# A change to a kernel

A Trainium2 kernel in raw Bass. Each change is traced through the code before it is run; then its result is given, and at the end why.

## The inputs

From the reference program:

~~~python
kernel_name = 'mk_adaln_d1_jaxref_r8_e801e7'
~~~

The reference program's inputs, by name, type and shape:

~~~text
L0_attn_x: float32 [16, 256, 128]
L0_attn_W_qkv: float32 [128, 384]
L0_attn_b_qkv: float32 [384]
L0_attn_W_out: float32 [128, 128]
L0_attn_b_out: float32 [128]
L0_ffn_weight: float32 [128, 128]
L0_ffn_bias: float32 [128]
L0_c: float32 [16, 128]
L0_wmod: float32 [128, 768]
~~~

## The kernel

This version passes the check below. Parts that the changes do not touch are left out, as marked.

~~~python
from contextlib import ExitStack
import concourse.bass as bass
from concourse import mybir
F32 = mybir.dt.float32
F32R = mybir.dt.float32r
FP8 = mybir.dt.float8e4
ALU = mybir.AluOpType
ACT = mybir.ActivationFunctionType
AX_X = mybir.AxisListType.X
P = 128
NB = 16
T = 256
QT = T // P
E = 128
H = 16
D = E // H
# ... lines 17 to 21 left out
LN_EPS = 1e-5
HALF = H // 2
QUAD = 4 * D
ROWS1 = 62
ROWS2 = 64
LEAD = 20
RING = 4
MODB_RING = 4
P1_BANKS = 3
P2_BANKS = 2
FIRST = 2
# ... lines 33 to 39 stand in the diff
        def ps(name, shape):
            return ctx.enter_context(nc.psum_tensor(name, shape, F32))
        def sem(name):
            return ctx.enter_context(nc.semaphore(name))
# ... lines 44 to 49 stand in the diff
        bout_bc = sb("bout_bc", [P, E])
        bffn_bc = sb("bffn_bc", [P, E])
        bv_bc = sb("bv_bc", [P, E])
        attn_bias = sb("attn_bias", [P, E])
        c_sb = sb("c_sb", [NB, E])
        c_exp = sb("c_exp", [NB, E])
        c_den = sb("c_den", [NB, E])
        c_sig = sb("c_sig", [NB, E])
        c_silu = sb("c_silu", [NB, E])
        cT = sb("cT", [P, NB])
        shiftT = sb("shiftT", [P, NB])
        scaleT = sb("scaleT", [P, NB])
        mod_rows = sb("mod_rows", [NB, 4, E])
# ... lines 63 to 67 left out
        wf_d = sb("wf_d", [P, E])
        wfT = sb("wfT", [P, E])
        ones_bc = sb("ones_bc", [P, P])
        x_all = sb("x_all", [P, NB, QT, E])
# ... lines 72 to 74 left out
        ve1 = sb("ve1", [P, 2, QT])
        minus_half = sb("minus_half", [P, QT])
        rstd1 = sb("rstd1", [P, 2, QT])
        xhat = sb("xhat", [P, 2, QT, E])
        hT = sb("hT", [P, 3, T])
        qk_full_sb = sb("qk_full_sb", [P, 2, T])
        qk_parts = sb("qk_parts", [P, 2, 2, 2, T], F32R)
        q_rows = sb("q_rows", [P, RING, HALF, T], F32R)
        k_rows = sb("k_rows", [P, RING, HALF, T], F32R)
        v_aug = sb("v_aug", [P, 2, QT * (H // 2), 3, 2 * D])
        neg_max = sb("neg_max", [P, 2, QT, 2, 4])
# ... lines 86 to 94 stand in the diff
        o_norm = sb("o_norm", [P, QT, E])
        onT = sb("onT", [P, T])
        modb = sb("modb", [P, MODB_RING, 4, E])
        wout_b = sb("wout_b", [P, 2, E])
        bias_b = sb("bias_b", [P, E])
        x_res = sb("x_res", [P, 2, QT, E])
        x1 = sb("x1", [P, QT, E])
        st2 = sb("st2", [P, QT, 6])
        mv2 = sb("mv2", [P, QT, 2])
        nm2 = sb("nm2", [P, QT])
        ve2 = sb("ve2", [P, QT])
# ... lines 106 to 114 left out
        hdT = sb("hdT", [P, T])
# ... lines 116 to 120 left out
        ps_p2 = ps("ps_p2", [P, P2_BANKS, 512])
        ps_o = ps("ps_o", [P, 512])
        ps_post = ps("ps_post", [P, 512])[:, 0:T]
        ps_pre = ps("ps_pre", [P, 512])[:, 0:T]
        c_loaded = sem("c_loaded")
        wmod_loaded = sem("wmod_loaded")
        wqkv_loaded = sem("wqkv_loaded")
# ... lines 128 to 131 left out
        rows_filled = [sem(f"rows_filled{i}") for i in range(RING)]
        cexp_ready = sem("cexp_ready")
        dve_setup = sem("dve_setup")
# ... lines 135 to 138 left out
        rows_full = sem("rows_full")
        modT_ready = sem("modT_ready")
        rows_ready = sem("rows_ready")
        rows_stored = sem("rows_stored")
        wfd_ready = sem("wfd_ready")
        bv_ready = sem("bv_ready")
        const_full = sem("const_full")
        const_ready = sem("const_ready")
        pads_ready = sem("pads_ready")
        minus_half_ready = sem("minus_half_ready")
        x_in = [sem("x0_in"), sem("x1_in"), sem("x2_x3_in"), sem("x_rest_in")]
        modb_in = [sem(f"modb_in{i}") for i in range(MODB_RING)]
        st1_done = sem("st1_done")
        rstd1_ready = sem("rstd1_ready")
        aggregated1 = sem("aggregated1")
        stats1_ready = sem("stats1_ready")
        xhat_ready = sem("xhat_ready")
        xT_full = sem("xT_full")
        hT_saved = sem("hT_saved")
        q_full = sem("q_full")
# ... lines 159 to 164 stand in the diff
        parts_stored = [sem("q_parts_stored"), sem("k_parts_stored")]
        laid_out = [sem(f"laid_out{i}") for i in range(RING)]
        v_full = sem("v_full")
        v_saved = sem("v_saved")
        p1_full = sem("p1_full")
        max_done = sem("max_done")
        max_high = sem("max_high")
        max_split = sem("max_split")
        maxT_full = sem("maxT_full")
        maxT_saved = sem("maxT_saved")
        max_placed = [sem("max_placed0"), sem("max_placed1")]
        p2_full = sem("p2_full")
# ... lines 177 to 208 left out
        def wait(eng, *needs):
            for s, n in needs:
                if n > 0:
                    eng.wait_ge(s, n)
        def has(b):
            return 0 <= b < NB
        def at1(b, s):
            return divmod(16 * b + s + LEAD, 16)
        def has1(b, s):
            return has(at1(b, s)[0])
        STEPS = range(-2, NB + 2)
# ... lines 220 to 223 left out
        def in_steps(c):
            return FIRST <= c < NB
        def modb_ready(b):
            return (modb_in[b % MODB_RING], 16 * (b // MODB_RING + 1))
        def centre2(eng, b):
            wait(eng, (rstd2_ready, b + 1))
            for n in range(QT):
                ins = eng.tensor_scalar(xh2[:, n, :], x1[:, n, :], nm2[:, n:n + 1], rstd2[:, n:n + 1],
                                        ALU.add, ALU.mult)
            ins.then_inc(norm2_steps, 1)
        def modulate2(eng, b):
            wait(eng, (norm2_steps, 2 * b + 1))
            eng.tensor_tensor(xm2[:, :, :], xh2[:, :, :],
                              modb[:, b % MODB_RING, 2:3, :].to_broadcast([P, QT, E]), ALU.mult
                              ).then_inc(norm2_steps, 1)
            wait(eng, (norm2_steps, 2 * b + 2))
            eng.tensor_tensor(h2[:, :, :], xm2[:, :, :],
                              modb[:, b % MODB_RING, 1:2, :].to_broadcast([P, QT, E]), ALU.add
                              ).then_inc(h2_ready, 1)
        def quantise(eng, b):
            blocks = lambda t: t[:, :, :].rearrange("p t (k n) -> p (t k) n", n=BLK)
            wait(eng, (scales_ready, b + 1), (hdT_full, b))
            eng.tensor_tensor(blocks(hq), blocks(h2), rs64[:, :].unsqueeze(2).to_broadcast([P, NBLK, BLK]),
                              ALU.mult, saturate=False).then_inc(hq_ready, 1)
            wait(eng, (hq_ready, b + 1))
            eng.tensor_tensor(blocks(hd), blocks(hq), sc64[:, :].unsqueeze(2).to_broadcast([P, NBLK, BLK]),
                              ALU.mult).then_inc(hd_ready, 1)
        def scale_x(eng, c):
            for n in range(QT):
# ... lines 253 to 258 stand in the diff
            sp.dma_start(c_sb[:, :], cond).then_inc(c_loaded, 16)
            sp.dma_start(x_all[:, 0:1, :, :], x_tok[:, 0:1]).then_inc(x_in[0], 16)
# ... lines 261 to 267 stand in the diff
            for dst, src in ((bout_bc, b_out), (bffn_bc, b_ffn)):
# ... lines 269 to 296 stand in the diff
                    sp.dma_start(q_rows[64 * r + ROWS1:64 * r + ROWS2, b % RING, 4 * half:4 * half + 4, :].bitcast(F32),
                                 maxT[8 * r:8 * r + 8, half, :].bitcast(F32)).then_inc(max_placed[half], 16)
            def load_modb(b):
                was = b - MODB_RING + 1
                wait(sp, (h2_ready, was), (wf_b_ready, was), (bffn_b_ready, was))
                sp.dma_start(modb[:, b % MODB_RING, :, :].rearrange("p a n -> p (a n)"),
                             mod_rows_dram[b:b + 1, :].to_broadcast([P, 4 * E])).then_inc(modb_in[b % MODB_RING], 16)
            def store(b):
# ... lines 305 to 321 stand in the diff
                    sp.wait_ge(rows_stored, 16)
                    load_modb(0)
                if has(b + 1) and b >= 0:
                    load_modb(b + 1)
                if has(b + 1):
                    place_max(b + 1, 0)
# ... lines 328 to 337 stand in the diff
        @block.gpsimd
        def _(pool):
            pool.memset(ident[:, :], 0.0).then_inc(ident_zero, 1)
            pool.wait_ge(ident_zero, 1)
            pool.affine_select(out=ident[:, :], in_=ident[:, :], compare_op=ALU.not_equal, fill=1.0, base=0,
                               pattern=[[-1, P]], channel_multiplier=1).then_inc(ident_ready, 1)
            pool.memset(minus_half[:, :], -0.5).then_inc(minus_half_ready, 1)
            pool.wait_ge(ident_ready, 1)
            pool.tensor_copy(ident_r[:, :], ident[:, :]).then_inc(ident_r_ready, 1)
            def fill_k(slot):
                pool.memset(k_rows[:, slot, :, :].bitcast(F32), 1.0).then_inc(rows_filled[slot], 1)
            def split_max(b, half):
# ... lines 350 to 352 left out
                pool.tensor_tensor(max_parts[:, :, :, 1, :], neg_max[:, half, :, :, :],
                                   max_parts[:, :, :, 0, :].bitcast(F32), ALU.subtract).then_inc(max_split, 1)
# ... lines 355 to 362 left out
            def low_part(c, kind, saved):
                wait(pool, (saved, 2 * (c - FIRST) + 2))
                pool.tensor_tensor(qk_parts[:, c % 2, kind, 1, :], qk_full_sb[:, kind, :],
                                   qk_parts[:, c % 2, kind, 0, :].bitcast(F32), ALU.subtract).then_inc(low_ready, 1)
# ... lines 367 to 369 left out
            def ffn_weights(b):
                wait(pool, (f_full, b), (x1b_ready, b))
                pool.tensor_tensor(wf_b[:, :], wfT[:, :], modb[:, b % MODB_RING, 3, :], ALU.mult
                                   ).then_inc(wf_b_ready, 1)
                pool.tensor_tensor(bffn_b[:, :], bffn_bc[:, :], modb[:, b % MODB_RING, 3, :], ALU.mult
                                   ).then_inc(bffn_b_ready, 1)
            def residual2(b):
                wait(pool, (bffn_b_ready, b + 1), (out_ready, b))
                pool.tensor_tensor(x1b[:, :, :], x1[:, :, :], bffn_b[:, :].unsqueeze(1).to_broadcast([P, QT, E]),
                                   ALU.add).then_inc(x1b_ready, 1)
            def attn_weights(b):
                wait(pool, modb_ready(b), (y_full, b - 1))
                pool.tensor_tensor(wout_b[:, b % 2, :], wout_sc[:, :], modb[:, b % MODB_RING, 0, :], ALU.mult
                                   ).then_inc(wout_b_ready, 1)
                pool.tensor_tensor(bias_b[:, :], attn_bias[:, :], modb[:, b % MODB_RING, 0, :], ALU.mult
                                   ).then_inc(bias_b_ready, 1)
                wait(pool, (bias_b_ready, b + 1), x_ready(b), (x1_ready, b - 1))
                pool.tensor_tensor(x_res[:, b % 2, :, :], x_all[:, b, :, :],
                                   bias_b[:, :].unsqueeze(1).to_broadcast([P, QT, E]), ALU.add
# ... lines 389 to 392 left out
            pool.memset(v_aug[:, :, :, 0:3:2, D:2 * D], 1.0)
            pool.memset(v_aug[:, :, :, 1, :], 0.0).then_inc(pads_ready, 1)
            for slot in range(1, RING):
                fill_k(slot)
            for b in STEPS:
                c = b + 3
                if b == 0:
                    pool.wait_ge(const_ready, 1)
                if has(b - 2):
                    if b - 2 != NB - 1:
                        quantise(pool, b - 2)
                    residual2(b - 2)
                if has(b + 1):
# ... lines 406 to 410 left out
                if has(b):
                    attn_weights(b)
                if has(b - 1):
                    ffn_weights(b - 1)
                if in_steps(c):
                    low_part(c, 1, k_saved)
                if has(b + 1):
                    split_max(b + 1, 1)
                if has(b - 1):
                    invert_deviation(b - 1)
                    if b != NB:
                        centre2(pool, b - 1)
                        modulate2(pool, b - 1)
        @block.scalar
        def _(act):
            def fill(rows, slot, scale, bias):
                act.activation(rows[:, slot, :, :], ident[:, 0:1].to_broadcast([P, HALF * T]).rearrange(
                    "p (i t) -> p i t", i=HALF), ACT.Copy, scale=scale, bias=bias).then_inc(rows_filled[slot], 1)
            act.wait_ge(c_loaded, 16)
            act.activation(c_exp[:, :], c_sb[:, :], ACT.Exp, scale=-1.0).then_inc(cexp_ready, 1)
            act.dma_start(x_all[:, 1:2, :, :], x_tok[:, 1:2]).then_inc(x_in[1], 16)
# ... lines 432 to 439 stand in the diff
                               bias=shiftT[:, c:c + 1]).then_inc(hT_saved, 1)
            def first_qk(c, kind, full):
                wait(act, (full, c + 1))
                act.activation(qk_parts[:, c % 2, kind, 0, :], ps_p2[:, kind, 0:T], ACT.Identity,
# ... lines 444 to 450 stand in the diff
                               ).then_inc(saved, 1)
            def save_v(b):
                wait(act, (v_full, b + 1), (pv_done, 4 * (b - 1)))
                act.activation(v_aug[:, b % 2, :, 0:3:2, 0:D],
                               ps_pre[:, :].rearrange("p (n r d) -> p n r d", r=2, d=D), ACT.Copy
                               ).then_inc(v_saved, 1)
            def save_maxT(b, half):
                wait(act, (maxT_full, 2 * b + half + 1), (max_placed[half], 32 * b))
                act.activation(maxT[:, half, :], ps_pre[0:16, 0:T], ACT.Copy).then_inc(maxT_saved, 1)
            def exponentials(b, u):
                v = u // 4
                needs = [(p2_full, 16 * b + u + 1)]
                if u % 4 == 0:
                    needs.append((pv_done, 4 * b + v - 1))
                wait(act, *needs)
                act.activation(probs[:, v % 2, u % 4, :], ps_p2[:, (16 * b + u) % P2_BANKS, :], ACT.Exp).then_inc(exp_done, 1)
            def save(b, full, reader, dst, src, saved, per=1):
                wait(act, (full, per * (b + 1)), (reader, b))
                act.activation(dst, src, ACT.Copy).then_inc(saved, 1)
# ... lines 470 to 479 stand in the diff
                c = b + 3
                for s in range(16):
                    if has(b):
                        exponentials(b, s)
                    if s == 1 and has(b - 1):
                        save(b - 1, pv_done, o_full, oT[:, :], ps_o[:, :], oT_saved, 4)
                    if s == 3 and in_steps(c):
                        save_hT(c)
                    if s == 3 and has(b - 2):
                        save(b - 2, hdT_full, f_full, hdT[:, :], ps_post[:, :], hdT_saved)
                    if s == 5 and in_steps(c):
                        save_qk(c, 0, q_full, q_saved)
                    if s == 7 and has(b + 1):
                        save_maxT(b + 1, 0)
                    if s == 7 and has(b - 1):
# ... lines 495 to 501 stand in the diff
        @block.vector
        def _(dve):
            done = [0]
            def step(ins):
                done[0] += 1
                ins.then_inc(dve_setup, 1)
                return done[0]
            dve.wait_ge(cexp_ready, 1)
            n = step(dve.tensor_scalar(c_den[:, :], c_exp[:, :], 1.0, None, ALU.add))
            dve.wait_ge(dve_setup, n)
            n = step(dve.reciprocal(c_sig[:, :], c_den[:, :]))
            dve.wait_ge(dve_setup, n)
            dve.tensor_tensor(c_silu[:, :], c_sb[:, :], c_sig[:, :], ALU.mult).then_inc(silu_ready, 1)
            def finish_stats(mv, nm, ve, aggregated, value):
                wait(dve, (aggregated, value))
                dve.tensor_scalar(nm[:, :], mv[:, :, 0], -1.0, None, ALU.mult)
                return dve.tensor_scalar(ve[:, :], mv[:, :, 1], LN_EPS, None, ALU.add)
            def stats1(c):
                wait(dve, x_ready(c))
                for n in range(QT):
                    ins = dve.bn_stats(st1[:, n, :], x_all[:, c, n, :])
                ins.then_inc(st1_done, 1)
            def aggregate1(c):
                wait(dve, (st1_done, c + 1), (xhat_ready, c - 1))
                for n in range(QT):
                    ins = dve.bn_aggr(mv1[:, n, :], st1[:, n, :])
                ins.then_inc(aggregated1, 1)
                finish_stats(mv1, nm1[:, c % 2], ve1[:, c % 2], aggregated1, c + 1).then_inc(stats1_ready, 1)
            def first_low_part(c, kind):
                wait(dve, (first_high, 2 * c + kind + 1))
                dve.scalar_tensor_tensor(qk_parts[:, c % 2, kind, 1, :], ps_p2[:, kind, 0:T],
                                         bqkv_col[:, kind:kind + 1], qk_parts[:, c % 2, kind, 0, :].bitcast(F32),
                                         ALU.add, ALU.subtract).then_inc(first_low, 1)
            stats1(0)
# ... lines 536 to 570 stand in the diff
            spread = lambda t: t[:, :].unsqueeze(2).to_broadcast([P, E // BLK, BLK])
            n = step(dve.tensor_reduce(wf_amax[:, :], wblk(wf_sb), AX_X, ALU.max, apply_absolute_value=True))
            dve.wait_ge(dve_setup, n)
            n = step(dve.tensor_scalar(wf_sc[:, :], wf_amax[:, :], SUB / FP6_MAX, SUB * SCALE_FLOOR, ALU.mult, ALU.max))
            dve.wait_ge(dve_setup, n)
            n = step(dve.reciprocal(wf_rs[:, :], wf_sc[:, :]))
            dve.wait_ge(dve_setup, n)
# ... lines 578 to 590 stand in the diff
                if s % HALF == 0:
                    needs.append((max_split, 2 * (b - 1) + half + 1))
                wait(dve, *needs)
                dve.tensor_reduce(neg_max[:, half, :, r, j],
                                  ps_p1[:, (16 * b + s) % P1_BANKS, :].rearrange("p (q k) -> p q k", q=QT), AX_X,
                                  ALU.max, negate=True).then_inc(max_done, 1)
            def heads_out(t):
                return t.rearrange("p (t h c) -> p t h c", t=QT, c=2 * D)
            def invert(b):
                wait(dve, (o_full, b + 1))
                dve.reciprocal(inv_den[:, :, :], heads_out(ps_o[:, :])[:, :, :, D]).then_inc(den_ready, 1)
            def normalise(b):
                wait(dve, (den_ready, b + 1), (onT_full, b))
                dve.tensor_tensor(o_norm[:, :, :].rearrange("p t (h d) -> p (t h) d", d=D),
                                  ps_o[:, :].rearrange("p (n c) -> p n c", c=2 * D)[:, :, 0:D],
                                  inv_den[:, :, :].rearrange("p t h -> p (t h)").unsqueeze(2)
                                  .to_broadcast([P, QT * H, D]), ALU.mult).then_inc(o_ready, 1)
            def residual1(b):
                wait(dve, (y_full, b + 1), (x_res_ready, b + 1), (x1b_ready, b))
                dve.tensor_tensor(x1[:, :, :], ps_post[:, :].rearrange("p (t e) -> p t e", t=QT),
                                  x_res[:, b % 2, :, :], ALU.add).then_inc(x1_ready, 1)
# ... lines 612 to 625 left out
            def block_scale(b):
                wait(dve, (amax_ready, b + 1))
                dve.tensor_scalar(sc64[:, :], amax[:, :], SUB / FP6_MAX, SUB * SCALE_FLOOR, ALU.mult, ALU.max
# ... lines 629 to 632 left out
            def finish(b):
                wait(dve, (f_full, b + 1), (x1b_ready, b + 1), (out_stored, 16 * b))
                dve.tensor_tensor(out_sb[:, :, :], ps_post[:, :].rearrange("p (t e) -> p t e", t=QT),
                                  x1b[:, :, :], ALU.add).then_inc(out_ready, 1)
            for b in STEPS:
                for s in range(16):
                    if has1(b, s):
                        maxima(*at1(b, s))
                    if s == 0 and has(b - 2):
                        block_max(b - 2)
                        block_scale(b - 2)
                        block_inverse(b - 2)
                        if b - 2 == NB - 1:
                            quantise(dve, b - 2)
                    if s == 4 and has(b - 1):
                        invert(b - 1)
                        normalise(b - 1)
                    if s == 6 and has(b - 2):
                        finish(b - 2)
                    if s == 13 and in_steps(b + 5):
# ... lines 653 to 663 stand in the diff
                        stats2(b - 1)
                        if b == NB:
                            centre2(dve, b - 1)
                            modulate2(dve, b - 1)
        @block.tensor
        def _(pe):
            pe.wait_ge(ident_ready, 1)
            pe.wait_ge(silu_ready, 1)
            pe.transpose(ps_pre[:, 0:NB], c_silu[:, :], ident[0:NB, 0:NB]).then_inc(cT_full, 1)
            pe.wait_ge(cT_ready, 1)
            pe.wait_ge(wmod_loaded, 16)
            for n in range(2):
                ins = pe.matmul(ps_post[:, n * NB:(n + 1) * NB], wmod_sb[:, n * E:(n + 1) * E], cT[:, :],
                                start=True, stop=True)
            ins.then_inc(mod_full, 1)
            def before_scores1(b, s):
                wait(pe, (max_done, 16 * b + s + 1 - P1_BANKS))
                if s == 0:
                    wait(pe, (laid_out[b % RING], 96 * (b // RING + 1)))
            def scores1(b, s, t):
                h = HEAD[s]
                r, i, slot = h % 2, h // 2, b % RING
                ins = pe.matmul(ps_p1[:, (16 * b + s) % P1_BANKS, t * T:(t + 1) * T],
                                q_rows[64 * r:64 * r + ROWS1, slot, i, t * P:(t + 1) * P],
                                k_rows[64 * r:64 * r + ROWS1, slot, i, :], start=True, stop=True)
                if t == QT - 1:
                    ins.then_inc(p1_full, 1)
            def before_scores2(b, u):
                wait(pe, (exp_done, 16 * b + u + 1 - P2_BANKS))
                if u % HALF == 0:
                    wait(pe, (max_placed[u // HALF], 32 * (b + 1)))
            def scores2(b, u, t):
                h = HEAD[u]
                r, i, slot = h % 2, h // 2, b % RING
                ins = pe.matmul(ps_p2[:, (16 * b + u) % P2_BANKS, t * T:(t + 1) * T],
                                k_rows[64 * r:64 * r + ROWS2, slot, i, t * P:(t + 1) * P],
                                q_rows[64 * r:64 * r + ROWS2, slot, i, :], start=True, stop=True)
                if t == QT - 1:
                    ins.then_inc(p2_full, 1)
            def values(b, v, tiles=range(QT)):
                half, r = v // 2, v % 2
                wait(pe, (exp_done, 16 * b + 4 * v + 4))
                if v == 0:
                    wait(pe, (v_saved, b + 1), (o_ready, b))
                for t in tiles:
                    for j in range(4):
                        at = v_aug[:, b % 2, t * (H // 2) + 4 * half + j, :, :].rearrange("p c d -> p (c d)")
                        ins = pe.matmul(ps_o[32 * j:32 * j + 32, half * T:(half + 1) * T],
                                        at[:, 2 * D * r:2 * D * r + 32], probs[:, v % 2, j, t * T:(t + 1) * T],
                                        start=(r == 0 and t == 0), stop=(r == 1 and t == QT - 1))
                if t == QT - 1:
                    ins.then_inc(pv_done, 1)
            def transpose_x(c, *before):
                wait(pe, (xhat_ready, c + 1), *before)
                for n in range(QT):
                    ins = pe.transpose(ps_pre[:, n * P:(n + 1) * P], xhat[:, c % 2, n, :], ident[:, :])
                ins.then_inc(xT_full, 1)
            def project_v(c, *before):
                wait(pe, (hT_saved, c + 1), *before)
                for t in range(QT):
                    ins = pe.matmul(ps_pre[:, t * P:(t + 1) * P], hT[:, c % 3, t * P:(t + 1) * P],
                                    wqkv_sb[:, 2 * E:3 * E], start=True, stop=True)
# ... lines 726 to 732 stand in the diff
                for t in range(QT):
                    ins = pe.matmul(ps_pre[0:2 * HALF, t * P:(t + 1) * P],
                                    max_parts[:, t, :, :, :].rearrange("p r a j -> p (r a j)"), ident_r[:, :],
                                    start=True, stop=True)
                ins.then_inc(maxT_full, 1)
            def transpose_o(b):
                wait(pe, (oT_saved, b + 1))
                for t in range(QT):
                    for half in range(2):
                        ins = pe.transpose(ps_o[:, t * T + half * P:t * T + (half + 1) * P],
                                           oT[:, half * T + t * P:half * T + (t + 1) * P], ident[:, :])
                ins.then_inc(o_full, 1)
            def transpose_norm(b):
                wait(pe, (o_ready, b + 1), (out_ready, b))
                for t in range(QT):
                    ins = pe.transpose(ps_post[:, t * P:(t + 1) * P], o_norm[:, t, :], ident[:, :])
# ... lines 749 to 754 left out
                ins.then_inc(y_full, 1)
            def transpose_hd(b):
                wait(pe, (hd_ready, b + 1), (x1_ready, b + 1))
                for t in range(QT):
                    ins = pe.transpose(ps_post[:, t * P:(t + 1) * P], hd[:, t, :], ident[:, :])
                ins.then_inc(hdT_full, 1)
            def linear(b):
                wait(pe, (hdT_saved, b + 1), (wf_b_ready, b + 1))
                for t in range(QT):
                    ins = pe.matmul(ps_post[:, t * P:(t + 1) * P], hdT[:, t * P:(t + 1) * P], wf_b[:, :],
# ... lines 765 to 777 stand in the diff
                if b == -1:
                    pe.wait_ge(ident_r_ready, 1)
                if b == 0:
                    pe.wait_ge(const_ready, 1)
                    pe.wait_ge(pads_ready, 1)
                    pe.wait_ge(first_low, 2 * FIRST)
                for s in range(0, 16, 2):
                    for u in (s, s + 1):
                        if has1(b, u):
                            before_scores1(*at1(b, u))
                            scores1(*at1(b, u), 0)
                        if has(b):
                            before_scores2(b, u)
                            scores2(b, u, 0)
                        if has1(b, u):
                            scores1(*at1(b, u), 1)
                        if has(b):
                            scores2(b, u, 1)
# ... lines 796 to 802 stand in the diff
                        transpose_hd(b - 2)
                    if s == 4 and pre:
# ... lines 805 to 817 stand in the diff
                        values(b, 0)
                    if s == 6 and has(b - 1):
                        transpose_norm(b - 1)
                    if s == 8 and pre:
                        project_qk(c, 1, k_full, ps_pre[:, :], (maxT_saved, 2 * (b + 1) + 1))
                    if s == 8 and has(b - 1):
# ... lines 824 to 835 stand in the diff
def kernel(**inputs):
    import numpy as _np
    import concourse.bacc as _bacc
    from concourse import mybir as _mybir
    from concourse.bass_utils import run_bass_kernel_spmd as _run
    nc = _bacc.Bacc("TRN2", target_bir_lowering=False, num_devices=1)
    arrays, args = {}, []
    for name in _INS:
        a = _np.ascontiguousarray(inputs[name])
        arrays[f"in_{name}_dram"] = a
        args.append(nc.dram_tensor(f"in_{name}_dram", a.shape, _mybir.dt.from_np(a.dtype), kind="ExternalInput").ap())
    for i, (shape, dtype) in enumerate(_OUTS):
        dt = _mybir.dt.from_np(_np.dtype(dtype))
        args.append(nc.dram_tensor(f"out_{i}_dram", shape, dt, kind="ExternalOutput").ap())
# ... lines 850 to 853 left out
~~~

## The check

Each version is built for the chip and then run in the instruction-level simulator with its race detector on. The run must end, and the outputs must be finite and agree with the reference within bounds. A version can fail by a data race, a semaphore race, a deadlock, NaN or inf, wrong values, a read of memory that it has not written, or a refusal by the build. The simulator fills memory that was never written with NaN and refuses most reads of bytes that still belong to an earlier tile.

## Change 1, to the kernel above

~~~diff
--- before.py
+++ after.py
@@ -33,7 +33,8 @@
 HEAD = [8 * (u // 8) + 2 * (u % 4) + (u % 8) // 4 for u in range(16)]
 def adaln_block(nc, x, w_qkv, b_qkv, w_out, b_out, w_ffn, b_ffn, cond, w_mod, out):
     mod_rows_dram = nc.dram_tensor("mod_rows_dram", [NB, 4 * E], F32, kind="Internal").ap()
-    parts_dram = nc.dram_tensor("parts_dram", [NB, 2, 2, D, 2, HALF, T], F32, kind="Internal").ap()
+    q_dram = nc.dram_tensor("q_dram", [NB, 2, D, 2, HALF, T], F32, kind="Internal").ap()
+    k_dram = nc.dram_tensor("k_dram", [NB, 2, D, 2, HALF, T], F32, kind="Internal").ap()
     with ExitStack() as ctx:
         def sb(name, shape, dt=F32):
             return ctx.enter_context(nc.sbuf_tensor(name, shape, dt))
@@ -44,6 +45,7 @@
         ident = sb("ident", [P, P])
         ident_r = sb("ident_r", [P, P], F32R)
         wqkv_sb = sb("wqkv_sb", [P, 3 * E])
+        wqk_sb = sb("wqk_sb", [P, 2, E])
         bqkv_col = sb("bqkv_col", [P, 3])
         wout_raw = sb("wout_raw", [P, E])
         wout_sc = sb("wout_sc", [P, E])
@@ -86,9 +88,7 @@
         max_parts = sb("max_parts", [P, QT, 2, 2, 4], F32R)
         maxT = sb("maxT", [16, 2, T], F32R)
         probs = sb("probs", [P, 2, 4, QT * T])
-        rows_sign, rows_sgn2, rows_neg, rows_abs = (
-            probs[0:NB, 1, i, :].rearrange("b (a n) -> b a n", a=4) for i in range(4))
-        rows_raw, rows_mag = (probs[0:NB, 0, i, :].rearrange("b (a n) -> b a n", a=4) for i in (2, 3))
+        rows_sign, rows_mag, rows_raw = (probs[0:NB, 1, i, 0:2 * E].rearrange("b (a n) -> b a n", a=2) for i in range(3))
         wmod_sb = probs[:, 0, 0:2, :].rearrange("p a n -> p (a n)")[:, 0:6 * E]
         oT = sb("oT", [P, QT * T])
         inv_den = sb("inv_den", [P, QT, H])
@@ -159,6 +159,7 @@
         q_saved = sem("q_saved")
         k_full = sem("k_full")
         k_saved = sem("k_saved")
+        wqk_ready = sem("wqk_ready")
         first_high = sem("first_high")
         first_low = sem("first_low")
         low_ready = sem("low_ready")
@@ -253,6 +254,25 @@
                 ins = eng.tensor_scalar(xhat[:, c % 2, n, :], x_all[:, c, n, :], nm1[:, c % 2, n:n + 1],
                                         rstd1[:, c % 2, n:n + 1], ALU.add, ALU.mult)
             ins.then_inc(xhat_ready, 1)
+        def store_part(eng, c, kind):
+            for u in range(2):
+                eng.dma_start((q_dram, k_dram)[kind][c, :, :, u].rearrange("r d i t -> (r d) i t"),
+                              qk_parts[:, c % 2, kind, u, :].bitcast(F32)).then_inc(parts_stored[kind], 16)
+        def lay_out(eng, c, kind):
+            wait(eng, (parts_stored[kind], 32 * (c + 1)), (p2_full, 16 * (c - RING + 1)))
+            if c < RING:
+                eng.wait_ge(rows_filled[c], 2)
+            for r in range(2):
+                part = (q_dram, k_dram)[kind][c, r].rearrange("d u i t -> d u (i t)")
+                if kind == 0:
+                    dst = q_rows[64 * r:64 * r + QUAD, c % RING, :, :].rearrange("a i t -> a (i t)")
+                    eng.dma_start(dst.bitcast(F32), part.unsqueeze(2).to_broadcast([D, 2, 2, HALF * T])
+                                  ).then_inc(laid_out[c % RING], 16)
+                else:
+                    for u in range(2):
+                        dst = k_rows[64 * r + u:64 * r + QUAD:2, c % RING, :, :].rearrange("a i t -> a (i t)")
+                        eng.dma_start(dst.bitcast(F32), part[:, u:u + 1, :].to_broadcast([D, 2, HALF * T])
+                                      ).then_inc(laid_out[c % RING], 16)
         block = ctx.enter_context(nc.Block())
         @block.sync
         def _(sp):
@@ -261,7 +281,9 @@
             sp.dma_start(wmod_sb[:, :], w_mod).then_inc(wmod_loaded, 16)
             sp.dma_start(wqkv_sb[:, :], w_qkv).then_inc(wqkv_loaded, 16)
             for n in range(3):
-                sp.dma_start(bqkv_col[:, n:n + 1], b_qkv[n * E:(n + 1) * E].rearrange("(p a) -> p a", a=1)
+                bias = b_qkv[n * E:(n + 1) * E]
+                sp.dma_start(bqkv_col[:, n:n + 1], bias.rearrange("(i x a) -> x i a", i=HALF, a=1) if n < 2 else
+                             bias.rearrange("(p a) -> p a", a=1), allow_slow_non_contiguous=True
                              ).then_inc(wqkv_loaded, 16)
             for dst, src in ((wout_raw[:, :], w_out), (wf_sb[:, :], w_ffn)):
                 sp.dma_start(dst, src).then_inc(weights_loaded, 16)
@@ -269,28 +291,6 @@
                 sp.dma_start(dst[:, :], src.rearrange("(a n) -> a n", a=1).to_broadcast([P, E])
                              ).then_inc(weights_loaded, 16)
             sp.dma_start(x_all[:, 2:4, :, :], x_tok[:, 2:4]).then_inc(x_in[2], 16)
-            def store_part(c, kind):
-                if c < FIRST:
-                    sp.wait_ge(first_low, 2 * c + kind + 1)
-                else:
-                    sp.wait_ge(low_ready, 2 * (c - FIRST) + kind + 1)
-                sp.dma_start(parts_dram[c, kind].rearrange("r d u i t -> i (r d) u t"),
-                             qk_parts[:, c % 2, kind, :, :].bitcast(F32)).then_inc(parts_stored[kind], 16)
-            def lay_out(c, kind):
-                wait(sp, (parts_stored[kind], 16 * (c + 1)), (p2_full, 16 * (c - RING + 1)))
-                if c < RING:
-                    sp.wait_ge(rows_filled[c], 2)
-                for r in range(2):
-                    part = parts_dram[c, kind, r].rearrange("d u i t -> d u (i t)")
-                    if kind == 0:
-                        dst = q_rows[64 * r:64 * r + QUAD, c % RING, :, :].rearrange("a i t -> a (i t)")
-                        sp.dma_start(dst.bitcast(F32), part.unsqueeze(2).to_broadcast([D, 2, 2, HALF * T])
-                                     ).then_inc(laid_out[c % RING], 16)
-                    else:
-                        for u in range(2):
-                            dst = k_rows[64 * r + u:64 * r + QUAD:2, c % RING, :, :].rearrange("a i t -> a (i t)")
-                            sp.dma_start(dst.bitcast(F32), part[:, u:u + 1, :].to_broadcast([D, 2, HALF * T])
-                                         ).then_inc(laid_out[c % RING], 16)
             def place_max(b, half):
                 wait(sp, (maxT_saved, 2 * b + half + 1))
                 for r in range(2):
@@ -305,17 +305,18 @@
                 wait(sp, (out_ready, b + 1))
                 sp.dma_start(out_tok[:, b:b + 1].rearrange("p a t e -> p (a t) e"), out_sb[:, :, :]
                              ).then_inc(out_stored, 16)
-            store_part(0, 0)
-            store_part(0, 1)
-            lay_out(0, 0)
-            lay_out(0, 1)
+            sp.wait_ge(first_low, 1)
+            store_part(sp, 0, 0)
+            lay_out(sp, 0, 0)
+            sp.wait_ge(first_low, 3)
+            store_part(sp, 1, 0)
+            sp.wait_ge(first_low, 4)
+            store_part(sp, 1, 1)
+            lay_out(sp, 1, 0)
+            lay_out(sp, 1, 1)
             sp.dma_start(x_all[:, 4:NB, :, :], x_tok[:, 4:NB]).then_inc(x_in[3], 16)
             sp.wait_ge(rows_ready, 1)
             sp.dma_start(mod_rows_dram, mod_rows[:, :, :].rearrange("b a n -> b (a n)")).then_inc(rows_stored, 16)
-            store_part(1, 0)
-            store_part(1, 1)
-            lay_out(1, 0)
-            lay_out(1, 1)
             for b in range(-1, NB + 2):
                 c = b + 3
                 if b == -1:
@@ -328,10 +329,12 @@
                 if has(b - 2):
                     store(b - 2)
                 if in_steps(c):
-                    store_part(c, 0)
-                    store_part(c, 1)
-                    lay_out(c, 0)
-                    lay_out(c, 1)
+                    sp.wait_ge(low_ready, 2 * (c - FIRST) + 1)
+                    store_part(sp, c, 0)
+                    sp.wait_ge(low_ready, 2 * (c - FIRST) + 2)
+                    store_part(sp, c, 1)
+                    lay_out(sp, c, 0)
+                    lay_out(sp, c, 1)
                 if has(b + 1):
                     place_max(b + 1, 1)
             sp.wait_ge(out_stored, 16 * NB)
@@ -432,8 +435,11 @@
             act.wait_ge(ident_ready, 1)
             fill(q_rows, 0, 0.0, 0.0)
             fill(k_rows, 0, 0.0, 1.0)
+            act.wait_ge(wqkv_loaded, 16 * 4)
+            act.activation(wqk_sb[:, :, :].rearrange("p k (x i) -> p k x i", i=HALF),
+                           wqkv_sb[:, 0:2 * E].rearrange("p (k i x) -> p k x i", k=2, i=HALF), ACT.Copy
+                           ).then_inc(wqk_ready, 1)
             act.wait_ge(modT_ready, 1)
-            act.wait_ge(wqkv_loaded, 16 * 4)
             def save_hT(c):
                 wait(act, (xT_full, c + 1), (v_full, c - 2))
                 act.activation(hT[:, c % 3, :], ps_pre[:, :], ACT.Identity, scale=scaleT[:, c:c + 1],
@@ -444,7 +450,7 @@
                                bias=bqkv_col[:, kind:kind + 1]).then_inc(first_high, 1)
             def save_qk(c, kind, full, saved):
                 wait(act, (full, c + 1), (low_ready, 2 * (c - FIRST - 1) + kind + 1),
-                     (parts_stored[kind], 16 * (c - 1)))
+                     (parts_stored[kind], 32 * (c - 1)))
                 bias = bqkv_col[:, kind:kind + 1]
                 act.activation(qk_full_sb[:, kind, :], ps_pre[:, :], ACT.Identity, bias=bias).then_inc(saved, 1)
                 act.activation(qk_parts[:, c % 2, kind, 0, :], ps_pre[:, :], ACT.Identity, bias=bias
@@ -470,10 +476,14 @@
             save_hT(0)
             first_qk(0, 0, q_full)
             first_qk(0, 1, k_full)
+            save_hT(1)
+            act.wait_ge(first_low, 2)
+            store_part(act, 0, 1)
+            first_qk(1, 0, q_full)
+            lay_out(act, 0, 1)
+            first_qk(1, 1, k_full)
             fill(q_rows, 1, 0.0, 0.0)
-            save_hT(1)
-            first_qk(1, 0, q_full)
-            first_qk(1, 1, k_full)
+            save_v(0)
             fill(q_rows, 2, 0.0, 0.0)
             fill(q_rows, 3, 0.0, 0.0)
             for b in STEPS:
@@ -495,7 +505,7 @@
                         save(b - 1, onT_full, y_full, onT[:, :], ps_post[:, :], onT_saved)
                     if s == 9 and in_steps(c):
                         save_qk(c, 1, k_full, k_saved)
-                    if s == 13 and has(b + 1):
+                    if s == 13 and has(b + 1) and b >= 0:
                         save_v(b + 1)
                     if s == 15 and has(b + 1):
                         save_maxT(b + 1, 1)
@@ -536,35 +546,17 @@
             aggregate1(0)
             dve.wait_ge(cT_full, 1)
             dve.tensor_copy(cT[:, :], ps_pre[:, 0:NB]).then_inc(cT_ready, 1)
-            stats1(1)
-            aggregate1(1)
             dve.wait_ge(rstd1_ready, 1)
             scale_x(dve, 0)
             dve.wait_ge(mod_full, 1)
             dve.tensor_copy(shiftT[:, :], ps_post[:, 0:NB])
             dve.tensor_scalar(scaleT[:, :], ps_post[:, NB:2 * NB], 1.0, None, ALU.add).then_inc(modT_ready, 1)
+            stats1(1)
+            aggregate1(1)
             dve.wait_ge(rstd1_ready, 2)
             scale_x(dve, 1)
             first_low_part(0, 0)
             first_low_part(0, 1)
-            dve.wait_ge(rows_full, 1)
-            rows_psum = ps_o[0:NB, :].rearrange("b (a n) -> b a n", a=4)
-            n = step(dve.tensor_copy(rows_raw[:, :, :], rows_psum))
-            dve.wait_ge(dve_setup, n)
-            step(dve.tensor_scalar(rows_sign[:, :, :], rows_raw[:, :, :], 0.0, 2.0, ALU.is_ge, ALU.mult))
-            step(dve.tensor_scalar(rows_neg[:, :, :], rows_raw[:, :, :], -1.0, None, ALU.mult))
-            dve.tensor_copy(mod_rows[:, 1, :], rows_raw[:, 1, :])
-            dve.tensor_scalar(mod_rows[:, 2, :], rows_raw[:, 2, :], 1.0, None, ALU.add)
-            dve.wait_ge(dve_setup, done[0])
-            step(dve.tensor_scalar(rows_sgn2[:, :, :], rows_sign[:, :, :], 1.0, None, ALU.subtract))
-            n = step(dve.tensor_tensor(rows_abs[:, :, :], rows_raw[:, :, :], rows_neg[:, :, :], ALU.max))
-            dve.wait_ge(dve_setup, n)
-            n = step(dve.tensor_scalar(rows_mag[:, :, :], rows_abs[:, :, :], 0.25, None, ALU.max))
-            dve.wait_ge(dve_setup, n)
-            dve.tensor_tensor(mod_rows[:, 0:4:3, :], rows_sgn2[:, 0:4:3, :], rows_mag[:, 0:4:3, :], ALU.mult
-                              ).then_inc(rows_ready, 1)
-            first_low_part(1, 0)
-            first_low_part(1, 1)
             dve.wait_ge(weights_loaded, 16 * 4)
             dve.wait_ge(wqkv_loaded, 16 * 4)
             wblk = lambda t: t[:, :].rearrange("p (k n) -> p k n", n=BLK)
@@ -578,13 +570,30 @@
             n = step(dve.tensor_tensor(wblk(wf_q), wblk(wf_sb), spread(wf_rs), ALU.mult, saturate=False))
             dve.wait_ge(dve_setup, n)
             dve.tensor_tensor(wblk(wf_d), wblk(wf_q), spread(wf_sc), ALU.mult).then_inc(wfd_ready, 1)
-            stats1(FIRST)
-            aggregate1(FIRST)
             n = step(dve.memset(ones_bc[:, :], 1.0))
             dve.tensor_scalar(wout_sc[:, :], wout_raw[:, :], float(E) ** -0.5, None, ALU.mult)
             dve.wait_ge(dve_setup, n)
             dve.tensor_scalar(bv_bc[:, :], ones_bc[:, :], bqkv_col[:, 2:3], None, ALU.mult
                               ).then_inc(bv_ready, 1)
+            dve.wait_ge(rows_full, 1)
+            rows_psum = ps_o[0:NB, :].rearrange("b (a n) -> b a n", a=4)
+            step(dve.tensor_scalar(rows_sign[:, :, :], rows_psum[:, 0:4:3, :], 0.0, 0.5, ALU.is_ge, ALU.subtract))
+            n = step(dve.tensor_scalar(rows_raw[:, :, :], rows_psum[:, 0:4:3, :], -1.0, None, ALU.mult))
+            dve.wait_ge(dve_setup, n)
+            n = step(dve.scalar_tensor_tensor(rows_mag[:, :, :], rows_raw[:, :, :], 0.25, rows_psum[:, 0:4:3, :],
+                                              ALU.max, ALU.max))
+            dve.tensor_copy(mod_rows[:, 1, :], rows_psum[:, 1, :])
+            dve.tensor_scalar(mod_rows[:, 2, :], rows_psum[:, 2, :], 1.0, None, ALU.add)
+            dve.wait_ge(dve_setup, n)
+            dve.scalar_tensor_tensor(mod_rows[:, 0:4:3, :], rows_sign[:, :, :], 2.0, rows_mag[:, :, :],
+                                     ALU.mult, ALU.mult).then_inc(rows_ready, 1)
+            first_low_part(1, 0)
+            first_low_part(1, 1)
+            stats1(FIRST)
+            aggregate1(FIRST)
+            dve.wait_ge(const_full, 1)
+            dve.tensor_copy(wfT[:, :], ps_o[:, 0:E])
+            dve.tensor_tensor(attn_bias[:, :], ps_o[:, E:2 * E], bout_bc[:, :], ALU.add).then_inc(const_ready, 1)
             def maxima(b, s):
                 half, r, j = s // HALF, s % HALF // 4, s % 4
                 needs = [(p1_full, 16 * b + s + 1)]
@@ -653,11 +662,6 @@
                         stats1(b + 5)
                     if s == 14 and in_steps(b + 5):
                         aggregate1(b + 5)
-                    if s == 8 and b == -1:
-                        dve.wait_ge(const_full, 1)
-                        dve.tensor_copy(wfT[:, :], ps_o[:, 0:E])
-                        dve.tensor_tensor(attn_bias[:, :], ps_o[:, E:2 * E], bout_bc[:, :], ALU.add
-                                          ).then_inc(const_ready, 1)
                     if s == 10 and has(b - 1):
                         residual1(b - 1)
                     if s == 11 and has(b - 1):
@@ -726,7 +730,7 @@
                 ins.then_inc(v_full, 1)
             def project_qk(c, kind, full, dst, *before):
                 wait(pe, (hT_saved, c + 1), *before)
-                pe.matmul(dst, wqkv_sb[:, kind * E:(kind + 1) * E], hT[:, c % 3, :], start=True, stop=True
+                pe.matmul(dst, wqk_sb[:, kind, :], hT[:, c % 3, :], start=True, stop=True
                           ).then_inc(full, 1)
             def transpose_max(b, half, *before):
                 wait(pe, (max_split, 2 * b + half + 1), *before)
@@ -765,13 +769,20 @@
                                     start=True, stop=True)
                 ins.then_inc(f_full, 1)
             pe.wait_ge(wqkv_loaded, 16 * 4)
-            for c in range(FIRST):
-                transpose_x(c, (hT_saved, c))
-                project_qk(c, 0, q_full, ps_p2[:, 0, 0:T], (first_low, 2 * c - 1))
-                project_qk(c, 1, k_full, ps_p2[:, 1, 0:T], (first_low, 2 * c))
-                if c == 0:
-                    pe.matmul(ps_o[0:NB, :], cT[:, :], wmod_sb[:, 2 * E:6 * E], start=True, stop=True
-                              ).then_inc(rows_full, 1)
+            transpose_x(0)
+            pe.wait_ge(wqk_ready, 1)
+            project_qk(0, 0, q_full, ps_p2[:, 0, 0:T])
+            project_qk(0, 1, k_full, ps_p2[:, 1, 0:T])
+            transpose_x(1, (hT_saved, 1))
+            pe.matmul(ps_o[0:NB, :], cT[:, :], wmod_sb[:, 2 * E:6 * E], start=True, stop=True).then_inc(rows_full, 1)
+            project_qk(1, 0, q_full, ps_p2[:, 0, 0:T], (first_low, 1))
+            project_qk(1, 1, k_full, ps_p2[:, 1, 0:T], (first_low, 2))
+            pe.wait_ge(rows_ready, 1)
+            pe.wait_ge(bv_ready, 1)
+            pe.wait_ge(wfd_ready, 1)
+            pe.transpose(ps_o[:, 0:E], wf_d[:, :], ident[:, :])
+            pe.matmul(ps_o[:, E:2 * E], bv_bc[:, :], wout_sc[:, :], start=True, stop=True).then_inc(const_full, 1)
+            project_v(0, (hT_saved, 2))
             for b in STEPS:
                 c = b + 3
                 pre = in_steps(c)
@@ -796,7 +807,7 @@
                     if s == 0 and has(b - 1):
                         values(b - 1, 3)
                     if s == 2 and pre:
-                        transpose_x(c, (maxT_saved, 2 * (b + 1)), (hT_saved, c))
+                        transpose_x(c, (maxT_saved, 2 * (b + 1)), (v_saved, b + 2))
                     if s == 2 and has(b - 1):
                         transpose_o(b - 1)
                     if s == 2 and has(b - 2):
@@ -805,13 +816,6 @@
                         project_qk(c, 0, q_full, ps_pre[:, :])
                     if s == 4 and has(b - 2):
                         linear(b - 2)
-                    if s == 6 and b == -1:
-                        pe.wait_ge(rows_ready, 1)
-                        pe.wait_ge(bv_ready, 1)
-                        pe.wait_ge(wfd_ready, 1)
-                        pe.transpose(ps_o[:, 0:E], wf_d[:, :], ident[:, :])
-                        pe.matmul(ps_o[:, E:2 * E], bv_bc[:, :], wout_sc[:, :], start=True, stop=True
-                                  ).then_inc(const_full, 1)
                     if s == 6 and has(b + 1):
                         transpose_max(b + 1, 0, (q_saved, 2 * (c - FIRST + 1)) if pre else (maxT_saved, 2 * (b + 1)))
                     if s == 6 and has(b):
@@ -824,12 +828,12 @@
                         project_out(b - 1)
                     if s == 10 and has(b):
                         values(b, 1)
-                    if s == 12 and has(b + 1):
+                    if s == 12 and has(b + 1) and b >= 0:
                         project_v(b + 1, (k_saved, 2 * (c - FIRST + 1)) if pre else (maxT_saved, 2 * (b + 1) + 1))
                     if s == 14 and has(b):
                         values(b, 2)
                     if s == 14 and has(b + 1):
-                        transpose_max(b + 1, 1, (v_saved, b + 2))
+                        transpose_max(b + 1, 1, (v_saved, b + 2), (k_saved, 2 * (c - FIRST + 1) if pre else 0))
 _INS = ['L0_attn_x', 'L0_attn_W_qkv', 'L0_attn_b_qkv', 'L0_attn_W_out', 'L0_attn_b_out', 'L0_ffn_weight',
         'L0_ffn_bias', 'L0_c', 'L0_wmod']
 _OUTS = [((16, 256, 128), 'float32')]
~~~

### Trace

1. The hunks, in order.
- DRAM: `parts_dram` becomes `q_dram` and `k_dram`, each [NB, 2, D, 2, HALF, T].
- `wqk_sb` [P, 2, E] is added, 1 KiB per partition.
- Row scratch becomes three views of `probs[0:NB, 1, i, 0:2*E]`. Semaphore `wqk_ready` is added.
- `store_part` and `lay_out` take an engine. There are two stores per part, so `parts_stored` rises by 32.
- The `bqkv_col` loads for n < 2 are permuted.
- The SP prologue and its loop waits on `first_low` and `low_ready` change.
- ACT: the `wqk_sb` copy, a 32-unit wait in `save_qk`, a prologue with DMAs and `save_v(0)`, and a guard `b >= 0` on `save_v`.
- DVE: setup is reordered, the row arithmetic is shortened, and `const_ready` is hoisted.
- PE: `project_qk` reads `wqk_sb`. The prologue gains the constants and `project_v(0)`. `transpose_x` waits on `(v_saved, b + 2)`, `project_v` has a `b >= 0` guard, and `transpose_max` half 1 has an extra wait.

2. Do the permuted weights meet the permuted store? ACT writes column x*8+i of `wqk_sb` from column i*16+x, with x = 0..15 and i = 0..7. Projection output partition x*8+i therefore holds feature i*16+x. The store target `"r d i t -> (r d) i t"` walks x = r*8+d, then i, then t, matching source partitions x*8+i. The bias view `"(i x a) -> x i a"` walks the same order. `lay_out` then reads [d, u, (i t)] for fixed r. This closes. The copy's source is loaded under `wqkv_loaded` 64 (four DMAs of 16), and PE waits `wqk_ready` before its first use.

3. Row arithmetic. `rows_sign` is (r >= 0) - 0.5, i.e. ±0.5. `rows_raw` is -r. `rows_mag` is max(max(-r, 0.25), r), which equals max(|r|, 0.25). The product is sign*2*mag, equal to the old sgn2*mag. Each VectorE op has at most one PSUM tensor input, as the Trainium skill's PSUM page requires. The first wait on `dve_setup` covers `rows_raw` and the earlier sign step. The second covers `rows_mag`. Every input starts at partition 0. The scratch sits in `probs` slot 1, while `wmod_sb` occupies slot 0. Exponentials write `probs` only after `p2_full`, which PE issues after `const_ready` at b = 0. Closed.

4. Can counts on `parts_stored[1]` be met by a mixture of two queues? ACT issues `store_part(act, 0, 1)`; SP issues the c = 1 store after `first_low` 4. That needs `first_high` 4, produced by ACT's `first_qk(1, 1, k_full)`. This stands after `lay_out(act, 0, 1)`, whose wait is `parts_stored[1] >= 32`. The 32 therefore comes only from c = 0. For `parts_stored[0]`, SP itself waits for 32 before storing c = 1. `laid_out[0]` receives 2 DMAs from SP and 4 from ACT, 96 in all, and PE waits for the full 96. Closed.

5. Does the prologue run through?
- DVE: `scale_x(0)`, `modT_ready`, `stats1(1)`, `scale_x(1)`. The `rstd1_ready` producer is left out.
- ACT: `save_hT(0)`, then `first_qk(0, ·)` after PE's first projections, then `save_hT(1)` on `xT_full` 2.
- PE: `transpose_x(1, (hT_saved, 1))`, the rows matmul into `ps_o`, then projections for c = 1 guarded by `first_low` 1 and 2, protecting the two `ps_p2` banks.
- DVE: weights, `wfd_ready`, `bv_ready`, then `rows_full` 1 and `rows_ready`. All DMAs for `weights_loaded` precede SP's first `first_low` wait.
- PE: waits `rows_ready`, overwrites `ps_o`, gives `const_full`, then `project_v(0, (hT_saved, 2))`.
- ACT: `fill(q_rows, 1, ...)`, then `save_v(0)` on `v_full` 1. Result: `v_saved` = 1.
No cycle is found here. The const operands `bv_bc` and `wf_d` carry their own semaphores, and `ps_o` is rewritten by `values` only after `const_ready`.

6. Loop trip b = -1 on PE: c = 2, so `pre` holds. At s = 2, `transpose_x(2, (maxT_saved, 0), (v_saved, 1))` needs 1 and has 1, which protects `ps_pre` from `save_v(0)`. At s = 6 `transpose_max(0, 0, (q_saved, 2))` follows the two reads by `save_qk(2, 0)`. At s = 8 `project_qk` needs `maxT_saved` 1. At s = 12 `has(0) and b >= 0` is false: no `project_v`. At s = 14 `transpose_max(0, 1, (v_saved, 1), (k_saved, 2))` is satisfied. ACT at s = 13 likewise skips `save_v`. At the end of the trip `v_full` = 1 and `v_saved` = 1, while `maxT_saved` reaches 2.

7. Loop trip b = 0 on PE: c = 3, `pre` true. At s = 2 the line is `transpose_x(c, (maxT_saved, 2 * (b + 1)), (v_saved, b + 2))`, giving waits `maxT_saved >= 2` and `v_saved >= 2`. Is there a second `v_saved` by then? `v_saved` rises only in `save_v`. Its next call is ACT's `if s == 13 and has(b + 1) and b >= 0: save_v(b + 1)` in trip 0, which waits `(v_full, 2)`. `v_full` rises only in `project_v`. Its next call is PE's s = 12 in trip 0, after the s = 2 wait on the same in-order PE stream. PE waits for ACT, and ACT waits for a PE instruction behind that wait.

8. Could the count be one higher through another call? Before the change, `save_v(0)` ran in trip -1 at s = 13. It is now hoisted and the guard removes that trip's call, so the total entering trip 0 remains 1. In a middle trip such as b = 5, calls save_v(0)..save_v(5) would have given 6 while the wait asks 7. Only b = -1 matches b + 2; for every b >= 0 up to 12 the demand is one too many. The `transpose_max(..., (v_saved, b + 2), ...)` at s = 14 uses the same number correctly, because it stands after s = 12.

9. Remaining places. `save_qk(2)` waits `parts_stored` 32, i.e. c = 0 stored, the last user of that `qk_parts` slot. SP's loop stores wait for low parts 1 and 2 per step; ACT's high part is written before, since the `saved` wait by Pool covers both. These close. The left-out lines hold parts of the Pool statistics, but the printed `v_saved` and `v_full` calls do not depend on them.

10. Weighing. The layout, row arithmetic and shared DMA semaphores close. The wait `(v_saved, b + 2)` in trip b = 0 cannot be met on any schedule. No race or wrong read was found ahead of it. The forecast is a deadlock: PE stops at step 0, s = 2, ACT then starves at its exponentials, and DVE, Pool and SP follow.

Verdict before the run: it deadlocks (chance of passing: 3 in 100).

### Result

The version deadlocked.

~~~text
DeadlockException: Deadlock detected!
simulate(): machine quiescent with 43 timeline(s) still parked — deadlock:
  core 0 I-116: parked on SemWait { wait: SyncWait { sync_type: semaphore, id: 163, ant_name: Some("maxT_saved"), wait_mode: sem_ge_imm, wait_value: Some(3), wait_reg: None }, receive_overhead_ns: 0 }
  core 0 I-1320: parked on SemWait { wait: SyncWait { sync_type: semaphore, id: 140, ant_name: Some("xT_full"), wait_mode: sem_ge_imm, wait_value: Some(4), wait_reg: None }, receive_overhead_ns: 4 }
  core 0 I-2481: parked on SemWait { wait: SyncWait { sync_type: semaphore, id: 158, ant_name: Some("p1_full"), wait_mode: sem_ge_imm, wait_value: Some(25), wait_reg: None }, receive_overhead_ns: 11 }
  core 0 I-3700: parked on SemWait { wait: SyncWait { sync_type: semaphore, id: 157, ant_name: Some("v_saved"), wait_mode: sem_ge_imm, wait_value: Some(2), wait_reg: None }, receive_overhead_ns: 29 }
~~~

## Trying a fix

Steps 7 and 8 found this fault: PE parks on `v_saved` 2 in trip 0, and `xT_full` 4 is `save_hT(3)` behind it. A repair must ask 1 in trips -1 and 0, then `b + 1`; only `transpose_x` runs before its trip's `save_v`.

~~~diff
--- before.py
+++ after.py
@@ -808,5 +808,5 @@
                         values(b - 1, 3)
                     if s == 2 and pre:
-                        transpose_x(c, (maxT_saved, 2 * (b + 1)), (v_saved, b + 2))
+                        transpose_x(c, (maxT_saved, 2 * (b + 1)), (v_saved, max(b, 0) + 1))
                     if s == 2 and has(b - 1):
                         transpose_o(b - 1)
~~~

Entering trips -1 and 0, `v_saved` stands at 1, and entering a later trip b at `b + 1`, so the wait is met by earlier calls and still guards `ps_pre` against `save_v(0)`. The half 1 `transpose_max` wait follows `project_v` and stays right. The `v_full` counts in `save_hT` and the 32-unit `parts_stored` counts also close. The remaining risk is a fault from trip 0 onwards that the deadlock hid; none is visible in the printed lines. Chance of passing: 91 in 100.

The patched version passed the check.

The run confirms that the smaller count ends the deadlock; the patched version was not run on a chip. It cures the fault and adds no excess order: from b = 0 on, the previous trip's half 1 `transpose_max` has already waited for that count. So "must ask" is too strict there: from trip 0 on the wait could also be left out. It gives up no part of the change. "only `transpose_x` runs before its trip's `save_v`" is false: `values(b, 0)` at s = 6 also waits on `v_saved` before it, correctly for `b + 1`.

## Why change 1 failed

A wait can be met only by increments whose producers do not themselves need an instruction behind that wait on the same in-order stream. The rule comes from the code. Before the change `transpose_x` waited on `(hT_saved, c)`, and the half 1 `transpose_max` ordered later writes of `ps_pre` after `save_v`. The same cycle would hang a chip, though no chip run is shown.

The trace in hindsight. Step 7 decided it, with the count confirmed in step 8.

One false statement stands in step 10: "ACT then starves at its exponentials". PE issues the scores for u = 2 and 3 before the blocked `transpose_x`, so `exponentials(0, 3)` has its `p2_full` 4. ACT stops just after it, in `save_hT(3)` at s = 3.

The patched version passed with the layout and row arithmetic unchanged, which agrees with steps 2 and 3. The `rstd1_ready` producer in step 5 lay in left-out lines.

To carry over. When a change hoists the first call of a looped producer into a prologue and adds waits on its count, tabulate the count at the exact place of each wait: `b + 2` fits after the producer's place in trip b, while before it, from b = 0 on, only `b + 1` exists.
